# A change to a kernel

A Trainium2 kernel in raw Bass. Each change is traced through the code before it is run; then its result is given, and at the end why.

## The inputs

From the reference program:

~~~python
kernel_name = 'mk_hybrid_d1_jaxref_r8_02cb15'
~~~

The reference program's inputs, by name, type and shape:

~~~text
L0_attn_a_x: float32 [2, 1024, 256]
L0_attn_a_w_qkv: float32 [256, 288]
L0_attn_a_b_qkv: float32 [288]
L0_attn_a_w_fc: float32 [256, 256]
L0_attn_a_b_fc: float32 [256]
L0_attn_b_Wq: float32 [256, 256]
L0_attn_b_Wk: float32 [256, 256]
L0_attn_b_Wv: float32 [256, 256]
L0_attn_b_Wo: float32 [256, 256]
L0_ffn_w12: float32 [8, 256, 256]
L0_ffn_w3: float32 [8, 256, 128]
L0_ffn_router_w: float32 [8, 256]
L0_ffn_expert_bias: float32 [8]
L0_ffn_sw1: float32 [1024, 256]
L0_ffn_sw2: float32 [1024, 256]
L0_ffn_sw3: float32 [256, 1024]
~~~

## The kernel

This version passes the check below. Parts that the changes do not touch are left out, as marked.

~~~python
from contextlib import ExitStack
import numpy as np
import concourse.bass as bass
from concourse import mybir
F32 = mybir.dt.float32
F32R = mybir.dt.float32r
BF16 = mybir.dt.bfloat16
U16 = mybir.dt.uint16
U32 = mybir.dt.uint32
ACT = mybir.ActivationFunctionType
ALU = mybir.AluOpType
AX = mybir.AxisListType
NB, N, E = 2, 1024, 256
H, D = 16, 16
P = 128
T = NB * N
TT = T // P
CH = 512
NCH = T // CH
TC = CH // P
KE = E // P
G = H // 4
STEPS = NB * G
QT = N // P
HALF = QT // 2
NEXP = 8
SHARED = 8
UNITS = SHARED + NEXP
FS = SHARED * NCH
RING = 3
SPAIRS = (2 * T // P + NEXP) // 2
SLOTS = 2 * SPAIRS * P
GBUFS = 8
RPAIRS = 4
POOL_EXPERTS = 6
LATE = 2 * SHARED - RING
ROUTE_BEHIND = {0: (0, 1), 1: (2, 3), 2: (4, 5), 6: (6,), 7: (7,)}
# ... lines 38 to 44 stand in the diff
NEG = -1e30
ROWS = 96
# ... lines 47 to 50 left out
SBANKS = 3
KM_BANKS = (0, 1, 2)
SU_BANKS = (3, 6, 7)
def score_units():
    units = []
    for qt in range(QT):
        if qt >= HALF:
            units += [(qt, 0, j, 1, CH, False) for j in range(4)]
# ... lines 59 to 76 left out
def units_behind_pieces(lead):
# ... lines 78 to 81 left out
    behind = [[] for _ in at]
    n = 0
    for s in range(1, STEPS):
        for u, t in enumerate(s - 1 - lead + through):
            while at[n] < t - 1e-9:
                n += 1
            behind[n].append((s, u))
    return behind
# ... lines 90 to 93 left out
INVERT_AT, DIVIDE_AT = (3, 21), (14, 34)
QKV = [[("kv", 0), ("q", 0), ("q", 1)],
# ... lines 96 to 103 stand in the diff
    return (l and len(range(s % SBANKS, STEPS, SBANKS))), s // SBANKS + 1
def wait(eng, sem, count):
    if not isinstance(count, int) or count > 0:
        eng.wait_ge(sem, count)
def split_product(pe, out, terms):
    for n, (lh, ll, rh, rl) in enumerate(terms):
        pe.matmul(out, lh, rh, start=n == 0, stop=False)
        pe.matmul(out, ll, rh, start=False, stop=False)
        last = pe.matmul(out, lh, rl, start=False, stop=n == len(terms) - 1)
    return last
def program(nc, x, w_a, b_a, fc_a, b_fc, w_b, fc_b, w_units, router, ebias, iota, consts, slopes, krows, out):
# ... lines 115 to 122 left out
    rows = nc.dram_tensor("rows", (T, E), F32).ap()
# ... lines 124 to 126 left out
    with ExitStack() as ctx:
# ... lines 128 to 140 left out
        ident = cst[:, 0, :]
        cstb = sb("cstb", [P, 3, P], BF16)
        identb, mask_q, mask_k = cstb[:, 0, :], cstb[:, 1, :], cstb[:, 2, :]
        bias_a = sb("bias_a", [P, 3], F32)
        wp_h, wp_l = (sb(f"wp_{n}", [P, KE, 768], F32R) for n in "hl")
# ... lines 146 to 181 left out
        xt_h, xt_l = region(0, [(f"xt_{n}", [P, KE, T], F32R) for n in "hl"])
        ot, inv = region(1, [("ot", [P, G // 2, T], F32), ("inv", [P, 2, N], F32)])
        yb, yr, hml = region(1, [("yb", [P, 2, CH], F32), ("yr", [P, 2, CH], F32), ("hml", [P, PBUFS, 3, CH], BF16)])
# ... lines 185 to 206 left out
        (vp,) = region(3, [("vp", [P, TT, H, 32], F32)])
# ... lines 208 to 219 left out
        o_ps = ctx.enter_context(nc.psum_tensor("o_ps", [P, N], F32))
        su_ps = [ctx.enter_context(nc.psum_tensor(f"su_ps{n}", [P, CH], F32)) for n in range(2)]
        bank = [st_ps[0][:, 0:CH], st_ps[0][:, CH:N], st_ps[1][:, 0:CH], st_ps[1][:, CH:N],
                o_ps[:, 0:CH], o_ps[:, CH:N], su_ps[0][:, :], su_ps[1][:, :]]
# ... lines 224 to 226 left out
        const_ready, w_split, ones_set = sem("const_ready"), sem("w_split"), sem("ones_set")
        early_split, unit_high_done, unit_low_done, exp_split, exp_high_done, exp_low_done = (
            sem(n) for n in ("early_split", "unit_high_done", "unit_low_done", "exp_split", "exp_high_done", "exp_low_done"))
        wexp_in, vp_set = [sem(f"wexp_in{e}") for e in range(NEXP)], sem("vp_set")
# ... lines 231 to 237 left out
        back_in, combined, shared_added = [sem(f"back_in{n}") for n in range(GBUFS)], sem("combined"), sem("shared_added")
        ln_stats, ln_aggr, ln_var, ln_rstd, xn_done = (sem(n) for n in ("ln_stats", "ln_aggr", "ln_var", "ln_rstd", "xn_done"))
        tr_done, xth_done, xtl_done = sem("tr_done"), sem("xth_done"), sem("xtl_done")
        qkv_done, evac_done, vt_done, vc_done = sem("qkv_done"), sem("evac_done"), sem("vt_done"), sem("vc_done")
        high_done, rest_done, mid_done, parts_done = (sem(n) for n in ("high_done", "rest_done", "mid_done", "parts_done"))
        parts_out = [sem(f"parts_out{n}") for n in range(PBUFS)]
# ... lines 244 to 254 left out
        g_ready, u_ready, silu_done, h_done, hh_done, hl_done, down_done = (
            sem(n) for n in ("g_ready", "u_ready", "silu_done", "h_done", "hh_done", "hl_done", "down_done"))
# ... lines 257 to 260 left out
            before, own = turns(l, s)
            return 16 * (TERMS * before + (TERMS, 2 * TERMS + 1)[l] * own)
# ... lines 263 to 269 stand in the diff
        def normal_rows(p, c):
            return xn2[:, c - 2, :, :] if p % 2 and c >= 2 else xn[:, c % 2, :, :]
# ... lines 272 to 278 left out
        def batch_parts_out(l, b, n):
            return 16 * len(range(n, split_index(l, NCH // NB * (b + 1), 0), PBUFS))
        block = ctx.enter_context(nc.Block())
        @block.sync
        def _(sp):
            for c in range(NCH):
                sp.dma_start(xs[:, TC * c:TC * c + TC, :], x_v[:, TC * c:TC * c + TC, :]).then_inc(x_in[c], 16)
# ... lines 286 to 306 left out
            def load_stack(l, s):
                b, g = divmod(s, G)
                for term, (pq, pk) in enumerate(PRODUCTS):
                    rows = slice(D * term, D * term + D)
                    sp.dma_start(qs[rows, s, :, :], q_parts[l][b, pq, :, 4 * g:4 * g + 4, :]).then_inc(stk_in[s], 16)
                    if l:
                        sp.dma_start(ks[rows, s, :, :], k_parts[l][b, pk, :, 4 * g:4 * g + 4, :]).then_inc(stk_in[s], 16)
                if l:
                    sp.dma_start(qs[ROWS:ROWS + ALIBI, s, :, :].bitcast(U16),
                                 slopes[:, 4 * g:4 * g + 4, :]).then_inc(stk_in[s], 16)
# ... lines 317 to 329 left out
            def gather_sums(S, part):
                sp.wait_ge(ou_done, 2 * S + part + 1)
                sp.dma_start(sums[:, 0, part, :], ou[D * (1 - S % 2):P:32, CH * part:CH * part + CH]).then_inc(sums_in, 16)
            def spread_inverses(S, part):
# ... lines 334 to 338 left out
                for j in range(4):
                    row = 32 * j + D * (S % 2)
                    sp.dma_start(inv[row:row + D, S % 2, CH * part:CH * part + CH],
                                 inverses[S, part, j].partition_broadcast(D)).then_inc(inv_in, 16)
            def attention(l):
                if l:
                    sp.wait_ge(down_done, FS)
                    sp.wait_ge(combined, 2 * TT)
                    load_key_rows()
# ... lines 348 to 362 stand in the diff
                send_maxima(l, 0)
# ... lines 364 to 394 left out
            def feed_forward(f):
                keep_rows(f, 0)
                keep_rows(f, 1)
                sp.wait_ge(fc_added, TT // 2 * (f + 1))
                for e in range(NEXP // 2):
                    load_expert(e)
                keep_rows(f, 2)
                keep_rows(f, 3)
                for e in range(NEXP // 2, NEXP):
                    load_expert(e)
                for n in range(RING, SHARED):
                    load_unit(f, n)
                load_unit(f, SHARED)
                load_unit(f, SHARED + 1)
                load_unit(f, SHARED + 2)
                for n in range(SHARED + RING, 2 * SHARED):
                    load_unit(f, n)
            attention(0)
            feed_forward(0)
            attention(1)
            feed_forward(1)
            for c in range(NCH):
                sp.wait_ge(combined, 2 * TT + 2 * TC * (c + 1))
                sp.wait_ge(shared_added, 2 * NCH + 2 * (c + 1))
                sp.dma_start(out_v[:, TC * c:TC * c + TC, :], xs[:, TC * c:TC * c + TC, :]).then_inc(out_sent, 16)
            sp.wait_ge(out_sent, 16 * NCH)
        @block.gpsimd
        def _(pool):
            pool.memset(mhalf[:, :], -0.5).then_inc(ones_set, 1)
            pool.memset(zero[:, :], 0.0).then_inc(ones_set, 1)
            def rstds(p, first=0, end=NCH):
                for c in range(first, end):
                    t = slice(TC * c, TC * c + TC)
                    pool.wait_ge(ln_aggr, TT * p + TC * (c + 1))
                    pool.tensor_scalar(ve[:, t], mv[:, t, 1], EPS, None, ALU.add).then_inc(ln_var, 1)
                    pool.wait_ge(ln_var, NCH * p + c + 1)
                    pool.tensor_tensor(rstd[:, t], ve[:, t], mhalf[:, :], ALU.pow).then_inc(ln_rstd, 1)
            def last_parts(l):
                for y in range(split_index(l, 0, 0), split_index(l, NCH, 0)):
                    pool.wait_ge(mid_done, y + 1)
                    pool.tensor_tensor(hml[:, y % PBUFS, 2, :], yr[:, y % 2, :], hml[:, y % PBUFS, 1, :], ALU.subtract).then_inc(parts_done, 1)
            def zero_inverses(l):
                for n in range(PBUFS):
                    pool.wait_ge(parts_out[n], batch_parts_out(l, NB - 1, n))
# ... lines 439 to 444 left out
            def split_weights(n, hi, lo, m):
                if n:
                    pool.wait_ge(wraw_in, 16 * (n + 1))
                    pool.tensor_copy(hi, wraw[:, :, 0:m]).then_inc(w_split, 1)
                pool.wait_ge(w_split, 2 * n + 1)
                pool.tensor_tensor(lo, wraw[:, :, 0:m], hi.bitcast(F32), ALU.subtract).then_inc(w_split, 1)
# ... lines 451 to 474 left out
            def gather(f):
                for b, count in enumerate(outs_count(SPAIRS * (f + 1))):
                    pool.wait_ge(outs_out[b], count)
                for n in range(2 * TT):
                    t, j = divmod(n, 2)
# ... lines 480 to 485 stand in the diff
                split_unit(f, 1)
                rstds(2 * f + 1, 2)
                split_unit(f, 2)
                for e in range(POOL_EXPERTS):
                    split_expert(f, e)
                fetch_rows(f)
                gather(f)
            pool.wait_ge(ones_set, 2)
            rstds(0, 0, 1)
            split_weights(0, wp_h[:, :, 0:3 * P], wp_l[:, :, 0:3 * P], 3 * P)
            rstds(0, 1)
            last_parts(0)
            zero_inverses(0)
            split_weights(1, rt_h[:, :, :], rt_l[:, :, :], P)
            pool.wait_ge(qkv_done, NCH * len(QKV[0]))
            split_weights(2, wp_h[:, :, :], wp_l[:, :, :], 768)
            add_bias()
# ... lines 503 to 509 stand in the diff
        @block.tensor
# ... lines 511 to 516 stand in the diff
                        pe.wait_ge(xtl_done, KE * NCH * p + before + 1)
# ... lines 518 to 559 stand in the diff
                qt, half, j0, share, width, diagonal = SU[u]
                n = NSU * step_no(l, s) + u
                if u == 0:
                    pe.wait_ge(stk_in[s % SBANKS], stk_count(l, s))
                    if l == 0 and s == G:
                        pe.wait_ge(keys_in[1], 16 * (TERMS + 1))
                out_b = bank[SU_BANKS[n % len(SU_BANKS)]]
                wait(pe, su_used, n - len(SU_BANKS) + 1)
                rows = ROWS + l * ALIBI
                for a in range(share):
                    c0 = a * width
                    last = pe.matmul(out_b[:, c0:c0 + width], qs[0:rows, s % SBANKS, j0 + a, P * qt:P * qt + P],
                                     key_stack(l, s)(j0 + a)[0:rows, CH * half:CH * half + width],
                                     start=True, stop=not diagonal)
                    if diagonal:
                        last = pe.matmul(out_b[:, c0 + width - P:c0 + width], identb, mask_q, start=False, stop=True)
                last.then_inc(su_ready, 1)
# ... lines 577 to 582 left out
            def key_major(l, s, q, j):
# ... lines 584 to 591 left out
                last = pe.matmul(bank[KM_BANKS[n % len(KM_BANKS)]][:, lo - CH * part:hi - CH * part], key_stack(l, s)(j)[0:rows, P * kt:P * kt + P],
                                 qs[0:rows, s % SBANKS, j, lo:hi], start=True, stop=not diagonal)
                if diagonal:
                    last = pe.matmul(bank[KM_BANKS[n % len(KM_BANKS)]][:, lo - CH * part:lo - CH * part + P], identb, mask_k, start=False, stop=True)
                last.then_inc(st_ready, 1)
            def values(l, s, q):
# ... lines 598 to 600 left out
                if kt == 0:
                    wait(pe, ou_done, 2 * S - 1 + part)
                pe.wait_ge(p_ready, PIECES * S + 4 * q + 4)
                lo, hi = queries(q)
                for j in range(4):
                    last = pe.matmul(o_ps[32 * j:32 * j + 32, lo:hi], vp[:, QT * b + kt, 4 * g + j if l else 4 * (g % 2), :],
                                     pt[:, kt % 2, j, lo:hi], start=kt == 0,
# ... lines 608 to 622 stand in the diff
                    key_major(l, s, q, j)
                    if j == PV_BEHIND and n // 4 >= PV_LAG:
                        values(l, *divmod(n // 4 - PV_LAG, len(QUADS)))
                    for ahead, u in UNITS_BEHIND[n]:
                        if u < len(SU):
                            query_major(l, ahead, u)
                        else:
                            transpose_maxima(l, ahead)
                    if s == STEPS - 1 and piece in FC_BEHIND:
                        output_projection(l, FC_BEHIND[piece])
                for q in range(len(QUADS) - PV_LAG, len(QUADS)):
                    values(l, STEPS - 1, q)
            def output_projection(l, tt):
                n, t = divmod(TT * l + tt, 2)
# ... lines 637 to 643 left out
                for i in range(G // 2):
                    last = pe.matmul(bank[6 + n % 2][:, E * t:E * t + E], ot[:, i, P * tt:P * tt + P], wfc[:, i, :],
# ... lines 646 to 663 left out
            def between(l):
                p = 2 * l + 1
                for c in range(2):
                    transpose_chunk(p, c)
                    output_projection(l, QT + 2 * c)
                    output_projection(l, QT + 2 * c + 1)
                up(l, 0)
                route(l, 0)
                route(l, 1)
                transpose_chunk(p, 2)
                for tt in range(QT + HALF, TT):
                    output_projection(l, tt)
                route(l, 2)
                transpose_chunk(p, 3)
                route(l, 3)
                up(l, 1)
                for c in range(NCH):
                    transpose_scores(l, c)
            def up(f, e):
                s = FS * f + e
                u, c = place(e)
                _, r = unit_turn(f, e // 2)
                tok = slice(CH * c, CH * c + CH)
# ... lines 687 to 690 left out
                wait(pe, h_done, s - 1)
# ... lines 692 to 694 left out
                    pe.wait_ge(found_used, f + 1)
                if e == 2 * SHARED:
# ... lines 697 to 702 stand in the diff
                         xt_h[:, k, tok], xt_l[:, k, tok]) for k in range(KE)]).then_inc(ready, 1)
            def down(f, e):
                s = FS * f + e
                u, c = place(e)
                _, r = unit_turn(f, e // 2)
# ... lines 708 to 714 left out
                for t in range(TC):
                    ts = slice(P * t, P * t + P)
                    out_b = bank[4 + 2 * (e % 2) + t // 2][:, E * (t % 2):E * (t % 2) + E]
                    terms = [(hh[:, e % 2, ts], wu[:, r, 0, 2 * E:]), (hl[:, e % 2, ts], wu[:, r, 0, 2 * E:]),
                             (hh[:, e % 2, ts], wu[:, r, 1, 2 * E:])]
                    for n, (left, right) in enumerate(terms):
                        last = pe.matmul(out_b, left, right, start=u == 0 and n == 0 and t % 2 == 0,
                                         stop=u == SHARED - 1 and n == 2, skip_group_check=True)
                last.then_inc(down_done, 1)
            def count_ranks(f):
                pe.wait_ge(rt_step, ROUTE * f + 2 * TT + 5)
                wait(pe, h_done, FS * f + 2)
                taken = chosen[:, :, :].rearrange("p e t -> p (e t)")
# ... lines 728 to 736 left out
            def routed(f):
# ... lines 738 to 777 left out
                def down_rows(i):
# ... lines 779 to 784 left out
                    for a in range(2):
                        ts = slice(P * a, P * a + P)
                        w = at.pop(2 * i + a)
                        last = split_product(pe, bank[6 + n % 2][:, E * a:E * a + E], [
# ... lines 789 to 799 left out
            def feed_forward(f):
                for e in range(2, 2 * SHARED):
                    if e == 3:
                        count_ranks(f)
                    if e == 7:
                        find_sources(f)
                    up(f, e)
                    if e == 2:
                        down(f, 0)
                    down(f, e - 1)
                down(f, 2 * SHARED - 1)
# ... lines 811 to 826 stand in the diff
                for k in range(KE):
                    n = KE * (NCH * p + c) + k
# ... lines 829 to 862 stand in the diff
                rows = slice(D * term, D * term + D)
                pq, pk = PRODUCTS[term]
                if term == 0:
                    act.wait_ge(st_ready, PIECES * (step_no(l, s - SBANKS) + 1))
                act.dma_start(qs[rows, r, :, :], q_parts[l][b, pq, :, 4 * g:4 * g + 4, :]).then_inc(stk_in[r], 16)
                if l:
                    act.dma_start(ks[rows, r, :, :], k_parts[l][b, pk, :, 4 * g:4 * g + 4, :]).then_inc(stk_in[r], 16)
                if l and term == 0:
                    act.dma_start(qs[ROWS:ROWS + ALIBI, r, :, :].bitcast(U16),
                                  slopes[:, 4 * g:4 * g + 4, :]).then_inc(stk_in[r], 16)
            def attention(l):
                def take_output(S, part):
                    act.wait_ge(pv_done, len(QUADS) * S + 1 + LAST_QUAD[part])
                    wait(act, ot_done, 2 * S + part - 1)
                    act.copy(ou[:, CH * part:CH * part + CH], o_ps[:, CH * part:CH * part + CH]).then_inc(ou_done, 1)
                for s in range(STEPS):
                    S = step_no(l, s)
                    for n in range(PIECES):
# ... lines 881 to 887 left out
                        act.activation(pt[:, kt % 2, j, lo:hi], bank[KM_BANKS[i % len(KM_BANKS)]][:, lo - CH * part:hi - CH * part], ACT.Exp,
                                       scale=1 / np.sqrt(D)).then_inc(p_ready, 1)
                        if 1 <= s < STEPS - 2 and n in LOAD_BEHIND:
                            load_stack(l, s + 2, LOAD_BEHIND.index(n))
# ... lines 892 to 896 left out
            def route(f, first, end):
                for c in range(first, end):
                    act.wait_ge(rt_done, NCH * f + c + 1)
                    act.activation(sg8[:, c, :], bank[4 + c][0:NEXP, :], ACT.Sigmoid).then_inc(sig_done, 1)
            def hidden(f, e):
                s = FS * f + e
# ... lines 903 to 908 stand in the diff
            def routed(f):
                def rows_high(i):
                    n = SPAIRS * f + i
                    act.wait_ge(rtr_done, n + 1)
                    wait(act, rup_done, n - 1)
                    act.copy(rx_h[:, n % 2, :, :].rearrange("p k m -> p (k m)"), bank[n % 2]).then_inc(rxh_done, 1)
                def gate(i):
                    n = SPAIRS * f + i
                    act.wait_ge(rup_done, n + 1)
                    wait(act, rh_done, n - 1)
                    act.activation(rsg[:, n % 2, :, :], bank[2 + n % 2].rearrange("p (a g m) -> p a g m", a=2, g=2)[:, :, 0, :],
                                   ACT.Silu).then_inc(rsilu_done, 1)
                def hidden_high(i):
                    n = SPAIRS * f + i
                    act.wait_ge(rht_done, n + 1)
                    wait(act, rdown_done, n - 1)
                    act.copy(rh_h[:, n % 2, :], bank[4 + n % 2][:, 0:2 * P]).then_inc(rhh_done, 1)
# ... lines 926 to 959 left out
            def feed_forward(f):
                for e in range(2 * SHARED):
                    unit_item(f, e)
                routed(f)
                for e in range(2 * SHARED, FS):
                    unit_item(f, e)
# ... lines 966 to 985 left out
        def _(dve):
            def stats(p, c):
                if p == 0:
                    dve.wait_ge(x_in[c], 16)
                elif p % 2:
                    dve.wait_ge(fc_added, TT // 2 * (p // 2) + 2 * (c + 1))
                else:
                    dve.wait_ge(shared_added, 2 * (c + 1))
                    dve.wait_ge(combined, 2 * TC * (c + 1))
                for t in range(TC * c, TC * c + TC):
                    dve.bn_stats(st[:, t, :], xs[:, t, :]).then_inc(ln_stats, 1)
                for t in range(TC * c, TC * c + TC):
                    dve.wait_ge(ln_stats, TT * p + t + 1)
                    dve.bn_aggr(mv[:, t, :], st[:, t, :]).then_inc(ln_aggr, 1)
            def normalise(p, c):
                dve.wait_ge(ln_rstd, NCH * p + c + 1)
                if p % 2 == 0 or c < 2:
                    wait(dve, tr_done, KE * (NCH * p + c - 1))
                for t in range(TC):
                    tt = TC * c + t
                    dve.tensor_scalar(normal_rows(p, c)[:, t, :], xs[:, tt, :], mv[:, tt, 0:1], rstd[:, tt:tt + 1],
                                      ALU.subtract, ALU.mult).then_inc(xn_done, 1)
            def lows(p, c):
                for k in range(KE):
                    n = KE * (NCH * p + c) + k
                    dve.wait_ge(xth_done, n + 1)
                    dve.tensor_tensor(xt_l[:, k, CH * c:CH * c + CH], tr_bank(p, c, k)[0],
                                      xt_h[:, k, CH * c:CH * c + CH].bitcast(F32), ALU.subtract).then_inc(xtl_done, 1)
            def split(l, c, m):
                y = split_index(l, c, m)
                dve.wait_ge(evac_done, qkv_index(l, c, m) + 1)
                dve.wait_ge(high_done, y + 1)
                wait(dve, parts_done, y - 1)
                dve.tensor_tensor(yr[:, y % 2, :], yb[:, y % 2, :], hml[:, y % PBUFS, 0, :], ALU.subtract).then_inc(rest_done, 1)
                dve.wait_ge(rest_done, y + 1)
                dve.tensor_copy(hml[:, y % PBUFS, 1, :], yr[:, y % 2, :]).then_inc(mid_done, 1)
            def split_chunk(l, c):
                for m in range(SPLIT[l]):
                    split(l, c, m)
                if l == 0:
                    n = qkv_index(l, c, 0)
                    dve.wait_ge(vt_done, c + 1)
# ... lines 1028 to 1053 stand in the diff
                n = NSU * S + u
                dve.wait_ge(su_ready, n + 1)
# ... lines 1056 to 1061 left out
            def maxima_parts(l, s):
# ... lines 1063 to 1068 left out
                src = bank[SU_BANKS[n % len(SU_BANKS)]][0:32, 0:P]
# ... lines 1070 to 1079 left out
            def divide(l, s, part):
                b, g = divmod(s, G)
                n0 = N * b + CH * part
                half = slice(CH * part, CH * part + CH)
                dve.wait_ge(inv_in, 64 * (2 * step_no(l, s) + part + 1))
                own = ot[:, g // 2, n0:n0 + CH]
                if g % 2 == 0:
                    dve.tensor_tensor(own, ou[:, half], inv[:, 0, half], ALU.mult).then_inc(ot_done, 1)
                else:
                    n = 2 * (STEPS // 2 * l + s // 2) + part
                    dve.tensor_tensor(ou[:, half], ou[:, half], inv[:, 1, half], ALU.mult).then_inc(odd_done, 1)
                    dve.wait_ge(odd_done, n + 1)
# ... lines 1092 to 1097 stand in the diff
                    if s + 1 < STEPS:
                        for u in range(NSU - 1):
                            for part in range(2):
                                if s and u == INVERT_AT[part]:
                                    invert(step_no(l, s - 1), part)
                                if s and u == DIVIDE_AT[part]:
                                    divide(l, s - 1, part)
                            maximum(l, s + 1, u)
                        maxima_parts(l, s + 1)
                invert(step_no(l, STEPS - 2), 0)
                divide(l, STEPS - 2, 0)
                invert(step_no(l, STEPS - 2), 1)
# ... lines 1110 to 1116 left out
            def between(l):
# ... lines 1118 to 1237 left out
            def hidden(f, e):
                s = FS * f + e
                a = e % 2
                dve.wait_ge(silu_done, s + 1)
# ... lines 1242 to 1247 stand in the diff
                done = FIND * f
                low, high = pos_partf[:, 1, :], pos_partf[:, 0, :]
# ... lines 1250 to 1261 left out
                if stage == 2:
                    dve.wait_ge(find_step, done + 4)
                    dve.tensor_scalar(at_tile[:, :, 0, :], is_tile[:, :, :], own_row, None, ALU.mult).then_inc(find_step, 1)
                    for j in range(2):
                        half = slice(TT * j, TT * j + TT)
                        last = dve.tensor_tensor(at_tile[:, half, 1, :], is_tile[:, half, :],
                                                 tile_nos[:, 0:TT].unsqueeze(2).to_broadcast([P, TT, 2 * SPAIRS]), ALU.mult)
                    last.then_inc(find_step, 1)
                if stage in (3, 4):
                    if stage == 3:
                        dve.wait_ge(rows_kept, 16 * NCH * (f + 1))
                    for n in range(TT * (stage - 3), TT * (stage - 2), TT // 2):
                        part = [P, TT // 2, P]
                        last = dve.tensor_tensor(in_tile[:, n:n + TT // 2, :], columns.unsqueeze(1).to_broadcast(part),
# ... lines 1276 to 1303 left out
            def add_shared(f, c):
                pair, r = divmod(c, 2)
                dve.wait_ge(down_done, FS * f + 2 * SHARED * (pair + 1) - 1 + r)
                if pair:
                    dve.wait_ge(combined, 2 * TT * f + 2 * TC * (c + 1))
                for half in range(2):
                    t = TC * c + 2 * half
                    rows = xs[:, t:t + 2, :].rearrange("p t e -> p (t e)")
                    dve.tensor_tensor(rows, bank[4 + 2 * r + half], rows, ALU.add).then_inc(shared_added, 1)
            def combine(f, n):
                t, j = divmod(n, 2)
                m = 2 * TT * f + n
                turn = (2 * TT // GBUFS) * f + n // GBUFS
                dve.wait_ge(back_in[n % GBUFS], 16 * (turn + 1))
                if n == 0:
                    dve.wait_ge(rt_step, ROUTE * (f + 1))
                    dve.wait_ge(shared_added, 2 * NCH * f + 4)
                wait(dve, combined, m)
                dve.scalar_tensor_tensor(xs[:, t, :], back[:, n % GBUFS, :], share[:, j, t:t + 1], xs[:, t, :], ALU.mult, ALU.add).then_inc(combined, 1)
            def routed(f):
# ... lines 1324 to 1335 left out
                def hidden_low(i):
                    n = SPAIRS * f + i
                    dve.wait_ge(rhh_done, n + 1)
                    wait(dve, rdown_done, n - 1)
# ... lines 1340 to 1347 left out
            def feed_forward(f):
                for e in range(2 * SHARED):
                    unit_item(f, e)
                add_shared(f, 0)
                add_shared(f, 1)
                routed(f)
# ... lines 1354 to 1380 stand in the diff
        bits = a.astype(np.float32).view(np.uint32) & 0xFFFF0000
# ... lines 1382 to 1403 left out
def kernel(**inputs):
    import concourse.bacc as bacc
    from concourse.bass_utils import run_bass_kernel_spmd
    def get(name):
        return np.asarray(inputs["L0_" + name])
# ... lines 1409 to 1441 left out
~~~

## The check

Each version is built for the chip and then run in the instruction-level simulator with its race detector on. The run must end, and the outputs must be finite and agree with the reference within bounds. A version can fail by a data race, a semaphore race, a deadlock, NaN or inf, wrong values, a read of memory that it has not written, or a refusal by the build. The simulator fills memory that was never written with NaN and refuses most reads of bytes that still belong to an earlier tile.

## Change 1, to the kernel above

~~~diff
--- before.py
+++ after.py
@@ -38,7 +38,12 @@
 FIND_BEHIND = {3: (0, 1), 4: (2, 3), 5: (4, 5)}
 FIND = 9
 EXPERT_BEHIND = {4: 6, 6: 7}
-COMBINE_BEHIND = {e: 2 for e in range(19, 32)}
+COMBINE_BEHIND = [{18: 3, 19: 3, 20: 3, 21: 1, 22: 3, 23: 3, 24: 1, 25: 1, 26: 1, 27: 3, 28: 3, 29: 3, 30: 3, 31: 1},
+                  {**{e: 3 for e in range(18, 28)}, 28: 2}]
+STATS_BEHIND = {21: 0, 24: 1}
+NORMAL_BEHIND = {25: 0, 26: 1}
+TURNED = {27: 0, 28: 1}
+ROOTS_BEHIND = 18
 WIDTH = 3 * E
 ROUTE = 2 * TT + 32
 EPS = 1e-5
@@ -96,8 +101,12 @@
        [("q", 0), ("q", 1), ("k", 0), ("k", 1), ("v", 0), ("v", 1)]]
 SPLIT = [3, 4]
 PBUFS = 6
+QKV_ORDER = [[(c, m) for c in range(NCH) for m in range(3)],
+             [(c, m) for c in (0, 1) for m in range(4)] + [(c, m) for c in (0, 1) for m in (4, 5)] +
+             [(c, m) for c in (2, 3) for m in range(6)]]
+FIRST_UNITS = {2: 4, 3: 8, 4: 12, 5: 16}
 def qkv_index(l, c, m):
-    return (l and NCH * len(QKV[0])) + len(QKV[l]) * c + m
+    return (l and NCH * len(QKV[0])) + QKV_ORDER[l].index((c, m))
 def split_index(l, c, m):
     return (l and NCH * SPLIT[0]) + SPLIT[l] * c + m
 def turns(l, s):
@@ -263,7 +272,12 @@
         def max_count(l, s):
             before, own = turns(l, s)
             return 16 * 3 * (before + own)
+        def qkv_bank(n):
+            first = NCH * len(QKV[0])
+            return bank[4 + n % 4] if n < first else bank[(n - first) % 3]
         def tr_bank(p, c, k):
+            if p == 2:
+                return bank[KE * c + k], None
             i = KE * c + k
             banks = 2 if p % 2 else 4
             return bank[4 - banks + i % banks], i - banks if i >= banks else None
@@ -348,15 +362,17 @@
                 for b in range(NB):
                     for c in range(NCH // NB * b, NCH // NB * (b + 1)):
                         send_parts(l, c)
+                        if l and b:
+                            load_stack(l, c - 1)
                     for n in range(PBUFS):
                         sp.wait_ge(parts_out[n], batch_parts_out(l, b, n))
                     if l == 0:
                         load_keys(b)
                     if b == 0:
                         load_stack(l, 0)
-                    else:
-                        for s in range(1, SBANKS):
-                            load_stack(l, s)
+                    elif l == 0:
+                        load_stack(l, 1)
+                        load_stack(l, 2)
                 if l == 0:
                     sp.wait_ge(w_split, 4)
                     sp.dma_start(wraw[:, :, :], w_b_v).then_inc(wraw_in, 16)
@@ -480,6 +496,8 @@
                     wait(pool, combined, 2 * TT * f + n - GBUFS + 1)
                     pool.indirect_dma_start(back[:, n % GBUFS, :], None, outs,
                                             bass.IndirectOffsetOnAxis(ap=pos[:, j, t:t + 1], axis=0)).then_inc(back_in[n % GBUFS], 16)
+                    if f == 0 and n == ROOTS_BEHIND:
+                        rstds(2, 0, 2)
             def feed_forward(f):
                 rstds(2 * f + 1, 0, 2)
                 split_unit(f, 0)
@@ -503,7 +521,7 @@
             feed_forward(0)
             pool.wait_ge(rdown_done, SPAIRS)
             pool.memset(vp[:, :, :, :].rearrange("p t h d -> p (t h d)"), 1.0).then_inc(vp_set, 1)
-            rstds(2)
+            rstds(2, 2)
             last_parts(1)
             zero_inverses(1)
             feed_forward(1)
@@ -511,6 +529,8 @@
         def _(pe):
             def transpose_chunk(p, c):
                 pe.wait_ge(xn_done, TT * p + TC * (c + 1))
+                if p == 2 and c < 2:
+                    pe.wait_ge(h_done, FS - 5 + c)
                 for k in range(KE):
                     out_b, before = tr_bank(p, c, k)
                     if before is not None:
@@ -518,42 +538,58 @@
                     for t in range(TC):
                         last = pe.transpose(out_b[:, P * t:P * t + P], normal_rows(p, c)[:, t, P * k:P * k + P], ident)
                     last.then_inc(tr_done, 1)
-            def qkv(l):
-                transpose_chunk(2 * l, 0)
-                transpose_chunk(2 * l, 1)
-                pe.wait_ge(w_split, 2 + 4 * l)
+            def qkv_group(l, c, m):
+                kind, mt = QKV[l][m]
+                tok = slice(CH * c, CH * c + CH)
+                n = qkv_index(l, c, m)
+                out_b = qkv_bank(n)
                 if l:
-                    pe.wait_ge(shared_added, 2 * NCH)
+                    wait(pe, evac_done, n - 2 if n >= qkv_index(1, 0, 3) else 0)
+                else:
+                    wait(pe, evac_done, n - 3)
+                    if n >= 4 and (n - 4) % 3 == 0:
+                        pe.wait_ge(vc_done, (n - 4) // 3 + 1)
+                if kind == "v":
+                    for t in range(2):
+                        tt = TC * c + 2 * mt + t
+                        ts = slice(P * tt, P * tt + P)
+                        last = split_product(pe, out_b[:, E * t:E * t + E], [
+                            (xt_h[:, k, ts], xt_l[:, k, ts], wp_h[:, k, 2 * E:], wp_l[:, k, 2 * E:]) for k in range(KE)])
+                else:
+                    col = P * (m if l == 0 else {"q": 0, "k": 2}[kind] + mt)
+                    last = split_product(pe, out_b, [
+                        (wp_h[:, k, col:col + P], wp_l[:, k, col:col + P], xt_h[:, k, tok], xt_l[:, k, tok])
+                        for k in range(KE)])
+                last.then_inc(qkv_done, 1)
+            def qkv_a():
+                transpose_chunk(0, 0)
+                transpose_chunk(0, 1)
+                pe.wait_ge(w_split, 2)
                 for c in range(NCH):
-                    pe.wait_ge(xtl_done, KE * (NCH * 2 * l + c + 1))
-                    tok = slice(CH * c, CH * c + CH)
-                    for m, (kind, mt) in enumerate(QKV[l]):
-                        n = qkv_index(l, c, m)
-                        out_b = bank[4 + n % 4]
-                        wait(pe, evac_done, n - 3)
-                        if l == 0 and (n - 4) >= 0 and (n - 4) % 3 == 0:
-                            pe.wait_ge(vc_done, (n - 4) // 3 + 1)
-                        if kind == "v":
-                            for t in range(2):
-                                tt = TC * c + 2 * mt + t
-                                ts = slice(P * tt, P * tt + P)
-                                last = split_product(pe, out_b[:, E * t:E * t + E], [
-                                    (xt_h[:, k, ts], xt_l[:, k, ts], wp_h[:, k, 2 * E:], wp_l[:, k, 2 * E:]) for k in range(KE)])
-                        else:
-                            col = P * (m if l == 0 else {"q": 0, "k": 2}[kind] + mt)
-                            last = split_product(pe, out_b, [
-                                (wp_h[:, k, col:col + P], wp_l[:, k, col:col + P], xt_h[:, k, tok], xt_l[:, k, tok])
-                                for k in range(KE)])
-                        last.then_inc(qkv_done, 1)
-                    if l == 0:
-                        n = qkv_index(l, c, 0)
-                        pe.wait_ge(evac_done, n + 1)
-                        for t in range(TC):
-                            last = pe.transpose(bank[4 + n % 4][:, 32 * t:32 * t + 32],
-                                                yb[0:32, split_index(l, c, 0) % 2, P * t:P * t + P], ident[0:32, 0:32])
-                        last.then_inc(vt_done, 1)
+                    pe.wait_ge(xtl_done, KE * (c + 1))
+                    for m in range(3):
+                        qkv_group(0, c, m)
+                    n = qkv_index(0, c, 0)
+                    pe.wait_ge(evac_done, n + 1)
+                    for t in range(TC):
+                        last = pe.transpose(bank[4 + n % 4][:, 32 * t:32 * t + 32],
+                                            yb[0:32, split_index(0, c, 0) % 2, P * t:P * t + P], ident[0:32, 0:32])
+                    last.then_inc(vt_done, 1)
                     if c + 2 < NCH:
-                        transpose_chunk(2 * l, c + 2)
+                        transpose_chunk(0, c + 2)
+            def qkv_b():
+                pe.wait_ge(w_split, 6)
+                pe.wait_ge(h_done, FS)
+                for c, m in QKV_ORDER[1]:
+                    if c >= 2 and m == 0:
+                        pe.wait_ge(xtl_done, KE * (2 * NCH + c + 1))
+                    if c == 3 and m in FIRST_UNITS:
+                        break
+                    qkv_group(1, c, m)
+                    if (c, m) == (0, 5):
+                        transpose_chunk(2, 2)
+                    if (c, m) == (2, 3):
+                        transpose_chunk(2, 3)
             def key_stack(l, s):
                 return (lambda j: ks[:, s // G, 0, :]) if l == 0 else (lambda j: ks[:, s % SBANKS, j, :])
             def query_major(l, s, u):
@@ -608,15 +644,19 @@
                                      stop=kt == (QT if part else HALF) - 1)
                 last.then_inc(pv_done, 1)
             def attention(l):
-                pe.wait_ge(evac_done, qkv_index(l, NCH - 1, len(QKV[l]) - 1) + 1)
                 if l == 0:
+                    pe.wait_ge(evac_done, qkv_index(0, NCH - 1, 2) + 1)
                     pe.wait_ge(vc_done, NCH)
                 pe.wait_ge(keys_in[0], 16 * (TERMS + 1 + l))
+                behind = {u: m for m, u in FIRST_UNITS.items()} if l else {}
                 for u in range(NSU - 1):
+                    if u in behind:
+                        qkv_group(1, 3, behind[u])
                     query_major(l, 0, u)
                 transpose_maxima(l, 0)
                 for ahead, u in UNITS_BEFORE:
                     query_major(l, ahead, u)
+                pe.wait_ge(evac_done, qkv_index(l, NCH - 1, len(QKV[l]) - 1) + 1)
                 for n in range(PIECES * STEPS):
                     s, piece = divmod(n, PIECES)
                     q, j = divmod(piece, 4)
@@ -697,6 +737,8 @@
                     pe.wait_ge(rxl_done, SPAIRS * (f + 1))
                 if e == 2 * SHARED + 1:
                     pe.wait_ge(rh_done, SPAIRS * (f + 1))
+                if f == 0 and e - 1 in TURNED:
+                    pe.wait_ge(xtl_done, KE * (2 * NCH + TURNED[e - 1] + 1))
                 for a, ready in enumerate((g_ready, u_ready)):
                     split_product(pe, bank[2 * (e % 2) + a], [
                         (wu[:, r, 0, E * a + P * k:E * a + P * k + P], wu[:, r, 1, E * a + P * k:E * a + P * k + P],
@@ -811,16 +853,21 @@
                 routed(f)
                 for e in range(2 * SHARED, FS):
                     up(f, e)
+                    if f == 0 and e in TURNED:
+                        transpose_chunk(2, TURNED[e])
                     if e > 2 * SHARED:
                         down(f, e - 1)
                 down(f, FS - 1)
             pe.wait_ge(const_ready, 3)
             pe.wait_ge(ones_set, 3)
-            for l in range(2):
-                qkv(l)
-                attention(l)
-                between(l)
-                feed_forward(l)
+            qkv_a()
+            attention(0)
+            between(0)
+            feed_forward(0)
+            qkv_b()
+            attention(1)
+            between(1)
+            feed_forward(1)
         @block.scalar
         def _(act):
             def x_hi(p, c):
@@ -829,34 +876,39 @@
                     act.wait_ge(tr_done, n + 1)
                     act.copy(xt_h[:, k, CH * c:CH * c + CH], tr_bank(p, c, k)[0]).then_inc(xth_done, 1)
             def qkv(l):
-                x_hi(2 * l, 0)
-                x_hi(2 * l, 1)
-                for c in range(NCH):
-                    for m, (kind, mt) in enumerate(QKV[l]):
-                        n = qkv_index(l, c, m)
-                        act.wait_ge(qkv_done, n + 1)
-                        src = bank[4 + n % 4]
-                        if kind == "v":
-                            act.wait_ge(vp_set, 1)
-                            tt = TC * c + 2 * mt
-                            values = src.rearrange("p (t g o m) -> p t g o m", t=2, o=2, m=4 * D)
-                            for t in range(2):
-                                for odd in range(2):
-                                    dst = vp[:, tt + t, :, D * odd:D * odd + D].rearrange("p (g o j) d -> p g o j d", o=2, j=4)
-                                    last = act.copy(dst[:, :, odd, :, :],
-                                                    values[:, t, :, odd, :].rearrange("p g (j d) -> p g j d", d=D))
-                            last.then_inc(evac_done, 1)
-                            continue
-                        y = split_index(l, c, m)
-                        bias = {"bias": bias_a[:, m:m + 1]} if l == 0 else {}
-                        wait(act, parts_out[y % PBUFS], 16 * (y // PBUFS))
-                        act.activation(hml[:, y % PBUFS, 0, :], src, ACT.Identity, **bias).then_inc(high_done, 1)
-                        wait(act, rest_done, y - 1)
-                        if l == 0 and m == 2:
-                            act.wait_ge(vt_done, c + 1)
-                        act.activation(yb[:, y % 2, :], src, ACT.Identity, **bias).then_inc(evac_done, 1)
-                    if c + 2 < NCH:
-                        x_hi(2 * l, c + 2)
+                if l == 0:
+                    x_hi(0, 0)
+                    x_hi(0, 1)
+                for c, m in QKV_ORDER[l]:
+                    kind, mt = QKV[l][m]
+                    n = qkv_index(l, c, m)
+                    act.wait_ge(qkv_done, n + 1)
+                    src = qkv_bank(n)
+                    if kind == "v":
+                        act.wait_ge(vp_set, 1)
+                        tt = TC * c + 2 * mt
+                        values = src.rearrange("p (t g o m) -> p t g o m", t=2, o=2, m=4 * D)
+                        for t in range(2):
+                            for odd in range(2):
+                                dst = vp[:, tt + t, :, D * odd:D * odd + D].rearrange("p (g o j) d -> p g o j d", o=2, j=4)
+                                last = act.copy(dst[:, :, odd, :, :],
+                                                values[:, t, :, odd, :].rearrange("p g (j d) -> p g j d", d=D))
+                        last.then_inc(evac_done, 1)
+                        if (c, m) == (0, 5):
+                            x_hi(2, 2)
+                        continue
+                    y = split_index(l, c, m)
+                    bias = {"bias": bias_a[:, m:m + 1]} if l == 0 else {}
+                    wait(act, parts_out[y % PBUFS], 16 * (y // PBUFS))
+                    act.activation(hml[:, y % PBUFS, 0, :], src, ACT.Identity, **bias).then_inc(high_done, 1)
+                    wait(act, rest_done, y - 1)
+                    if l == 0 and m == 2:
+                        act.wait_ge(vt_done, c + 1)
+                    act.activation(yb[:, y % 2, :], src, ACT.Identity, **bias).then_inc(evac_done, 1)
+                    if l == 0 and m == 2 and c + 2 < NCH:
+                        x_hi(0, c + 2)
+                    if l and (c, m) == (2, 3):
+                        x_hi(2, 3)
             def load_stack(l, s, term):
                 b, g = divmod(s, G)
                 r = s % SBANKS
@@ -903,6 +955,8 @@
                 act.wait_ge(g_ready, s + 1)
                 wait(act, h_done, s - 1)
                 act.activation(sg[:, e % 2, :], bank[2 * (e % 2)], ACT.Silu).then_inc(silu_done, 1)
+                if f == 0 and e in TURNED:
+                    x_hi(2, TURNED[e])
                 act.wait_ge(h_done, s + 1)
                 wait(act, down_done, s - 1)
                 act.copy(hh[:, e % 2, :], hf[:, e % 2, :]).then_inc(hh_done, 1)
@@ -1028,26 +1082,43 @@
                     src = bank[4 + n % 4][:, 0:32 * TC].rearrange("p (t m) -> p t m", m=32)[:, :, D:32]
                     dve.tensor_copy(vp[:, TC * c:TC * c + TC, 0, 0:D], src)
                     dve.tensor_copy(vp[:, TC * c:TC * c + TC, 4, D:32], src).then_inc(vc_done, 1)
-            def qkv(l):
-                p = 2 * l
-                if l == 0:
-                    stats(p, 0)
-                    stats(p, 1)
-                    normalise(p, 0)
-                    stats(p, 2)
-                    normalise(p, 1)
-                lows(p, 0)
-                if l == 0:
-                    stats(p, 3)
-                lows(p, 1)
-                normalise(p, 2)
-                split_chunk(l, 0)
-                lows(p, 2)
-                normalise(p, 3)
-                split_chunk(l, 1)
-                lows(p, 3)
-                split_chunk(l, 2)
-                split_chunk(l, 3)
+            def qkv_a():
+                stats(0, 0)
+                stats(0, 1)
+                normalise(0, 0)
+                stats(0, 2)
+                normalise(0, 1)
+                lows(0, 0)
+                stats(0, 3)
+                lows(0, 1)
+                normalise(0, 2)
+                split_chunk(0, 0)
+                lows(0, 2)
+                normalise(0, 3)
+                split_chunk(0, 1)
+                lows(0, 3)
+                split_chunk(0, 2)
+                split_chunk(0, 3)
+            def qkv_b():
+                add_shared(0, 2)
+                split(1, 0, 0)
+                stats(2, 2)
+                split(1, 0, 1)
+                normalise(2, 2)
+                split(1, 0, 2)
+                split(1, 0, 3)
+                split_chunk(1, 1)
+                lows(2, 2)
+                add_shared(0, 3)
+                stats(2, 3)
+                split(1, 2, 0)
+                normalise(2, 3)
+                split(1, 2, 1)
+                split(1, 2, 2)
+                split(1, 2, 3)
+                lows(2, 3)
+                split(1, 3, 0)
+                split(1, 3, 1)
             def maximum(l, s, u):
                 qt, half, j0, share, width, _ = SU[u]
                 S = step_no(l, s)
@@ -1092,6 +1163,8 @@
                     dve.tensor_tensor(own, own, ou[:, half], ALU.add).then_inc(ot_done, 1)
             def attention(l):
                 for u in range(NSU - 1):
+                    if l and u - 2 in (FIRST_UNITS[2], FIRST_UNITS[3]):
+                        split(1, 3, 2 if u - 2 == FIRST_UNITS[2] else 3)
                     maximum(l, 0, u)
                 maxima_parts(l, 0)
                 for s in range(STEPS):
@@ -1242,6 +1315,8 @@
                 dve.wait_ge(u_ready, s + 1)
                 wait(dve, hl_done, s - 1)
                 dve.tensor_tensor(hf[:, a, :], bank[2 * a + 1], sg[:, a, :], ALU.mult).then_inc(h_done, 1)
+                if f == 0 and e in TURNED:
+                    lows(2, TURNED[e])
                 dve.wait_ge(hh_done, s + 1)
                 dve.tensor_tensor(hl[:, a, :], hf[:, a, :], hh[:, a, :].bitcast(F32), ALU.subtract).then_inc(hl_done, 1)
             def find(f, stage):
@@ -1354,27 +1429,23 @@
                 taken = 0
                 for e in range(2 * SHARED, FS):
                     unit_item(f, e)
-                    for _ in range(COMBINE_BEHIND.get(e, 0)):
+                    if f == 0 and e in STATS_BEHIND:
+                        stats(2, STATS_BEHIND[e])
+                    if f == 0 and e in NORMAL_BEHIND:
+                        normalise(2, NORMAL_BEHIND[e])
+                    for _ in range(COMBINE_BEHIND[f].get(e, 0)):
                         combine(f, taken)
                         taken += 1
-                while taken < 2 * TT:
-                    combine(f, taken)
-                    taken += 1
-                if f == 0:
-                    stats(2, 0)
-                    stats(2, 1)
-                    normalise(2, 0)
-                add_shared(f, 2)
-                add_shared(f, 3)
-                if f == 0:
-                    stats(2, 2)
-                    normalise(2, 1)
-                    stats(2, 3)
-            for l in range(2):
-                qkv(l)
-                attention(l)
-                between(l)
-                feed_forward(l)
+            qkv_a()
+            attention(0)
+            between(0)
+            feed_forward(0)
+            qkv_b()
+            attention(1)
+            between(1)
+            feed_forward(1)
+            add_shared(1, 2)
+            add_shared(1, 3)
 def parts_of(a):
     found = []
     for _ in range(3):
~~~

### Trace

1. The diff, in order.
   - Constants: `COMBINE_BEHIND` becomes one dict per layer; `STATS_BEHIND`, `NORMAL_BEHIND`, `TURNED`, `ROOTS_BEHIND`, `QKV_ORDER` and `FIRST_UNITS` are new. `qkv_index` follows the order list.
   - Banks: `qkv_bank` puts layer 1 on banks 0..2. `tr_bank` for p=2 gives banks 2c+k.
   - SP: layer 1 loads stack 1 after `send_parts(1, 2)` and stack 2 after `send_parts(1, 3)`.
   - Pool: `rstds(2)` splits into `rstds(2, 0, 2)` inside `gather` and `rstds(2, 2)` before `last_parts(1)`.
   - PE: `qkv_a`/`qkv_b`, transposes behind units 27 and 28, an `xtl_done` wait in `up`, four QKV groups moved into attention(1).
   - ACT: `x_hi` behind units 27 and 28 and inside `qkv`.
   - DVE: stats, normalise, lows and `add_shared` are spread over feed_forward(0) and `qkv_b`; two splits move into attention(1).

2. Combine totals. Layer 0: 3+3+3+1+3+3+1+1+1+3+3+3+3+1 = 32. Layer 1: 10·3+2 = 32. Both equal 2·TT = 32, so removing the `while taken` loop loses no combine.

3. Can `rstds(2, 0, 2)` inside `gather` stall the combines?
   - Pool reaches it after n=18, whose own wait is combined ≥ 11.
   - It needs `ln_aggr` 36 and 40. `stats(2, 0)` at e=21 needs combined ≥ 8, and 9 stand. `stats(2, 1)` at e=24 needs 16, and 9+1+3+3 = 16 stand.
   - Those 16 use gathers 0..15, already issued. `normalise(2, 0)` at e=25 waits for `ln_rstd` 9, which Pool then gives. The combines at e=24..26 take n=16, 17, 18, also issued.
   - No cycle arises here.

4. Do the transposes behind units 27 and 28 collide on PSUM banks?
   - After up(27) on banks 2,3, chunk 0 goes to banks 0,1, last used by up(26). The wait is `h_done` ≥ FS-5+0 = 27, so hidden(26) has read them.
   - up(28) rewrites banks 0,1 after `xtl_done` ≥ 2·(8+0+1) = 18, which is `lows(2, 0)` finished.
   - Chunk 1 goes to banks 2,3 with `h_done` ≥ 28, and up(29) waits for 20.
   - The Trainium skill asks that PSUM be guarded by bank and quadrant across engines; these waits do so.

5. Layer 1 QKV banks. n=12, 13, 14 take banks 0, 1, 2 after `h_done` ≥ 32. n=15 takes bank 0 with `evac_done` ≥ 13, so n=12 is evacuated. A late trip, (3,2), is n=32 on bank 2 with `evac_done` ≥ 30, covering n=29. These are ordered.

6. Transposes of chunks 2 and 3 use banks 4,5 and 6,7, which hold the sums of down(30) and down(31). `transpose_chunk(2, 2)` needs `xn_done` ≥ 44, hence `normalise(2, 2)`, hence `stats(2, 2)` with `shared_added` ≥ 6, hence `add_shared(0, 2)` has read banks 4,5. The same chain covers banks 6,7 with `shared_added` ≥ 8. The banks are safe if that chain can run.

7. Can it run? Pool's new sequence after feed_forward(0) is the `vp` memset, `rstds(2, 2)`, then `last_parts(1)`.
   - `rstds(2, 2)` runs c=2 and c=3. Its wait is `pool.wait_ge(ln_aggr, TT * p + TC * (c + 1))`: 32+12 = 44 for c=2, and 32+16 = 48 for c=3.
   - Pool therefore does not enter `last_parts(1)` until all of `stats(2, 3)` has aggregated.

8. DVE's side, `qkv_b` in order: `add_shared(0, 2)`, `split(1, 0, 0)`, `stats(2, 2)`, `split(1, 0, 1)`, `normalise(2, 2)`, `split(1, 0, 2)`, `split(1, 0, 3)`, `split_chunk(1, 1)`, `lows(2, 2)`, `add_shared(0, 3)`, `stats(2, 3)`.
   - `split` contains `wait(dve, parts_done, y - 1)`, with y = 4·3 + 4c + m = 12+4c+m in layer 1.
   - `last_parts(0)` runs y=0..11, so `parts_done` stands at 12.
   - `split(1, 0, 0)`: y=12 wants 11, met.
   - `stats(2, 2)` brings `ln_aggr` to 44; Pool does c=2 of `rstds` and raises `ln_rstd` to 11.
   - `split(1, 0, 1)`: y=13 wants 12, met. `normalise(2, 2)` wants `ln_rstd` 11, met.
   - `split(1, 0, 2)`: y=14 wants `parts_done` ≥ 13.

9. Who can raise `parts_done` to 13? The printed increment is in Pool's `last_parts`: `ALU.subtract).then_inc(parts_done, 1)`, for y=12 in `last_parts(1)`. Pool is at c=3 of `rstds(2, 2)`, waiting for `ln_aggr` ≥ 48. The remaining four come from `stats(2, 3)`, which DVE issues only after the split it is blocked in. DVE waits for Pool and Pool waits for DVE.

10. Could another line break the ring?
    - The `ln_aggr` increments are in `stats`, and no other call of `stats(2, 3)` stands in the new program; `STATS_BEHIND` names only chunks 0 and 1. Even `stats` for another pass cannot come earlier, since DVE's next calls are behind the blocked split.
    - In the old code `stats(2, 3)` ended feed_forward(0), ahead of every layer 1 split, so an unsplit `rstds(2)` finished first. That order is what moved.
    - Both waits are unconditional on timing: 13 and 48 are reached on no schedule.

11. Remaining places, briefly. SP's `load_stack(1, 1)` after `send_parts(1, 2)` reads batch 0 parts, whose `parts_out` was waited for. The splits at u=6 and u=10 follow QKV groups issued before units 4 and 8, so they add no cycle. Key-major banks 0..2 wait for the last `evac_done`. None of these is reached before the stall of step 9.

12. Forecast: the bank and slot guards traced hold, and the first fault met is the cycle of steps 7 to 9, certain on every schedule. DVE should stop in `split(1, 0, 2)` on `parts_done` ≥ 13, and Pool in `rstds(2, 2)` on `ln_aggr` ≥ 48. The run is expected to hang at the start of layer 1.

Verdict before the run: it deadlocks (chance of passing: 3 in 100).

### Result

The version deadlocked.

~~~text
DeadlockException: Deadlock detected!
simulate(): machine quiescent with 55 timeline(s) still parked — deadlock:
  core 0 I-1160: parked on SemWait { wait: SyncWait { sync_type: semaphore, id: 170, ant_name: Some("ln_aggr"), wait_mode: sem_ge_imm, wait_value: Some(48), wait_reg: None }, receive_overhead_ns: 35 }
  core 0 I-14605: parked on SemWait { wait: SyncWait { sync_type: semaphore, id: 182, ant_name: Some("rest_done"), wait_mode: sem_ge_imm, wait_value: Some(15), wait_reg: None }, receive_overhead_ns: 8 }
  core 0 I-18269: parked on SemWait { wait: SyncWait { sync_type: semaphore, id: 184, ant_name: Some("parts_done"), wait_mode: sem_ge_imm, wait_value: Some(13), wait_reg: None }, receive_overhead_ns: 7 }
[cut]
~~~

## Trying a fix

Step 9 found this ring: I-1160 is Pool's wait for ln_aggr 48, I-18269 is DVE's for parts_done 13. I-14605, rest_done 15, is ACT at y=16, held by the blocked y=14 split. The list of 55 is cut.

~~~diff
--- before.py
+++ after.py
@@ -448,4 +448,6 @@
             def last_parts(l):
                 for y in range(split_index(l, 0, 0), split_index(l, NCH, 0)):
+                    if y == split_index(1, 2, 0):
+                        rstds(2, 3)
                     pool.wait_ge(mid_done, y + 1)
                     pool.tensor_tensor(hml[:, y % PBUFS, 2, :], yr[:, y % 2, :], hml[:, y % PBUFS, 1, :], ALU.subtract).then_inc(parts_done, 1)
@@ -522,5 +524,5 @@
             pool.wait_ge(rdown_done, SPAIRS)
             pool.memset(vp[:, :, :, :].rearrange("p t h d -> p (t h d)"), 1.0).then_inc(vp_set, 1)
-            rstds(2, 2)
+            rstds(2, 2, 3)
             last_parts(1)
             zero_inverses(1)
~~~

Pool now serves y=12 to 19 before waiting for ln_aggr 48. DVE needs parts_done 18 at most before stats(2, 3), and ln_rstd 12 only after split y=20, so neither side blocks. Layer 0 stops at y=11 and is untouched. The main risk is a fault hidden so far: buffers in left-out region lines may still be in use when the earlier layer 1 QKV results are written. Chance of passing: 77 in 100.

The patched version passed the check.

The run confirms that the ring of step 9 was the fault, and that nothing behind it fails the check; the patched version was not run on a chip. The patch cures the fault: Pool serves y=12..19, then waits for `ln_aggr` 48, and the early `rstds(2, 0, 2)` and DVE's interleaving stay. `stats(2, 3)` could instead move ahead of `split(1, 0, 2)` with `add_shared(0, 3)`, at the cost of part of that interleaving. The two hunks work as a pair. The forecast's worry about left-out region lines was a guess, and the check found no such fault.

## Why change 1 failed

The rule comes from the code's in-order waits: a wait cannot be met by an increment that stands, on its own engine's queue or through another engine, behind that same wait. The old kernel issued `stats(2, 3)` in feed_forward(0), before any layer 1 split, so an unsplit `rstds(2)` could finish ahead of `last_parts(1)`. A chip would hang too: neither count can be reached.

The trace in hindsight. Steps 7 to 9 decided it, and they hold. Of the two chains that step 6 left open, the one for banks 4,5 runs on DVE as far as `normalise(2, 2)`; the one for banks 6,7 cannot run in the failing version, since `add_shared(0, 3)` and `stats(2, 3)` stand behind the blocked split. The guards of step 4 stand ahead of the stall. The late trip of step 5, the transposes of step 6 and the order in step 11 lie behind it and were not tested by the failing run; the patched version keeps those lines and passed.

To carry over. When per-chunk work is interleaved on one engine, check whether the partner engine's loops over the same chunks must be split as well; the split points need not be the same, as long as no ring of waits is left. For each wait in the new order, find the increment that meets it and what stands ahead of that on its own queue.
